# Fused split-area attention and layer-norm kernel: reworked waits in the sync engine's stack rebuild, a constant fill given to another engine, and an ordering wait around the softmax normaliser

A Trainium2 kernel in raw Bass, reviewed for correctness before it was run.

## The reference

~~~python
import numpy as np
import jax
import jax.numpy as jnp
def _softmax(x, axis=-1):
    return jax.nn.softmax(x, axis=axis)
def _gelu(x):
    return jax.nn.gelu(x, approximate=True)
def _silu(x):
    return jax.nn.silu(x)
def _sigmoid(x):
    return jax.nn.sigmoid(x)
def _layernorm(x, axis=-1, eps=1e-5):
    m = jnp.mean(x, axis=axis, keepdims=True)
    v = jnp.var(x, axis=axis, keepdims=True)
    return (x - m) / jnp.sqrt(v + eps)
def _scatter_add(tgt, idx, src, axis=0):
    return tgt.at[idx].add(src)
def _segment_sum(src, seg, n):
    return jax.ops.segment_sum(src, seg, n)
kernel_name = 'mk_conv_seq_d1_conv_nchw256_9dba5c'
def setup_inputs(seed: int = 0):
    np.random.seed(seed)
    _w = jnp.asarray
    def _rec_inputs():
        import jax
        import jax.numpy as jnp
        _gk = jax.random.key(seed)
        x = 7.22e-05 + 1 * jax.random.normal(jax.random.fold_in(_gk, 1), (8, 256, 64, 64), jnp.float32)
        return x
    x = _rec_inputs()
    def _L0_conv_setup():
        import jax, jax.numpy as jnp
        import numpy as np
        B, C, H, W = (8, 256, 64, 64)
        S = 2
        A = S * S
        NH = 8
        EPS = 1e-05
        key = jax.random.key(seed)
        ks = jax.random.split(key, 4)
        scale = 0.02
        return {'x': jax.random.normal(ks[0], (B, C, H, W), jnp.float32), 'W_in': jax.random.normal(ks[1], (A, 3 * C, C), jnp.float32) * scale, 'b_in': jnp.zeros((A, 3 * C), jnp.float32), 'W_out': jax.random.normal(ks[2], (A, C, C), jnp.float32) * scale, 'b_out': jnp.zeros((A, C), jnp.float32), 'gamma': jnp.ones((C,), jnp.float32), 'beta': jnp.zeros((C,), jnp.float32)}
    _L0_conv_all = _L0_conv_setup()
    _L0_conv_in = {k: v for k, v in _L0_conv_all.items() if k in ('W_in', 'b_in', 'W_out', 'b_out', 'gamma', 'beta', )}
    del _L0_conv_all
    return {
        "x": x,
        "L0_conv_W_in": _L0_conv_in["W_in"],
        "L0_conv_b_in": _L0_conv_in["b_in"],
        "L0_conv_W_out": _L0_conv_in["W_out"],
        "L0_conv_b_out": _L0_conv_in["b_out"],
        "L0_conv_gamma": _L0_conv_in["gamma"],
        "L0_conv_beta": _L0_conv_in["beta"],
    }
def reference(x, L0_conv_W_in, L0_conv_b_in, L0_conv_W_out, L0_conv_b_out, L0_conv_gamma, L0_conv_beta):
    import jax
    import jax.numpy as jnp
    def _L0_conv_ref(x, W_in, b_in, W_out, b_out, gamma, beta):
        import jax, jax.numpy as jnp
        import numpy as np
        B, C, H, W = (8, 256, 64, 64)
        S = 2
        A = S * S
        NH = 8
        EPS = 1e-05
        b, c, h, w = x.shape
        ah, aw = (h // S, w // S)
        L = ah * aw
        dh = c // NH
        xa = x.reshape(b, c, S, ah, S, aw).transpose(0, 2, 4, 3, 5, 1).reshape(b, A, L, c)
        qkv = jnp.einsum('balc,adc->bald', xa, W_in) + b_in[None, :, None, :]
        q, k, v = jnp.split(qkv, 3, axis=-1)
        q = q.reshape(b, A, L, NH, dh)
        k = k.reshape(b, A, L, NH, dh)
        v = v.reshape(b, A, L, NH, dh)
        scale = jnp.asarray(dh, x.dtype) ** (-0.5)
        scores = jnp.einsum('balhd,bamhd->bahlm', q * scale, k)
        attn = jax.nn.softmax(scores, axis=-1)
        o = jnp.einsum('bahlm,bamhd->balhd', attn, v).reshape(b, A, L, c)
        o = jnp.einsum('balc,adc->bald', o, W_out) + b_out[None, :, None, :]
        y = o + xa
        mu = jnp.mean(y, axis=-1, keepdims=True)
        var = jnp.mean((y - mu) ** 2, axis=-1, keepdims=True)
        y = (y - mu) * jax.lax.rsqrt(var + EPS) * gamma + beta
        out = y.reshape(b, S, S, ah, aw, c).transpose(0, 5, 1, 3, 2, 4).reshape(b, c, h, w)
        return out
    def _gn(v, G=32, eps=1e-5):
        B_, C_, H_, W_ = v.shape
        g = v.reshape(B_, G, C_ // G, H_, W_)
        m = jnp.mean(g, axis=(2, 3, 4), keepdims=True)
        s = jnp.var(g, axis=(2, 3, 4), keepdims=True)
        return ((g - m) / jnp.sqrt(s + eps)).reshape(v.shape)
    def _ln_c(v, eps=1e-6):
        m = jnp.mean(v, axis=1, keepdims=True)
        s = jnp.var(v, axis=1, keepdims=True)
        return (v - m) / jnp.sqrt(s + eps)
    def _ln_t(v, eps=1e-5):
        m = jnp.mean(v, axis=-1, keepdims=True)
        s = jnp.var(v, axis=-1, keepdims=True)
        return (v - m) / jnp.sqrt(s + eps)
    def _to_tokens(v):
        B_, C_, H_, W_ = v.shape
        return v.reshape(B_, C_, H_ * W_).transpose(0, 2, 1)
    def _from_tokens(t, like):
        B_, C_, H_, W_ = like.shape
        return t.transpose(0, 2, 1).reshape(B_, C_, H_, W_)
    x = _L0_conv_ref(x, L0_conv_W_in, L0_conv_b_in, L0_conv_W_out, L0_conv_b_out, L0_conv_gamma, L0_conv_beta)
    return x
_drawn_inputs = setup_inputs
def setup_inputs(seed=0):
    import zlib
    import numpy as np
    out = dict(_drawn_inputs(seed))
    spreads = {'L0_conv_b_in': (0.0, 0.1),
     'L0_conv_b_out': (0.0, 0.1),
     'L0_conv_gamma': (1.0, 0.2),
     'L0_conv_beta': (0.0, 0.1)}
    factors = {'L0_conv_W_in': 8.0}
    for name, (base, spread) in spreads.items():
        noise = np.random.default_rng([zlib.crc32(name.encode()), seed]).standard_normal(out[name].shape)
        drawn = base * np.exp(spread * noise) if base else spread * noise
        out[name] = jnp.asarray(drawn.astype(out[name].dtype))
    for name, factor in factors.items():
        out[name] = (out[name] * factor).astype(out[name].dtype)
    return out
~~~

## The kernel before

This version failed with a data race:

~~~text
RaceCondition: Serialization hazard (Pool instruction with Q7 core 6 writing SBUF partitions 96-111 then Pool instruction with Q7 core 0 writing SBUF partitions 96-111): the earlier instruction is Pool instruction #6 and engine Pool is only synchronized with Pool instructions through #4 when the current instruction issues; two Q7 cores both reading, or both writing, the same 16 SBUF partitions at the same time can corrupt data and hang the Pool engine (seen on trn2 hardware). Make the Pool engine wait for the earlier instruction's completion before it issues the current one.
Earlier instruction:
I-628 :  PL Memset out=[dt.float32@mean_w_set:[[128, 128], [1, 128]]] mode=Const constant=998244352  update:S[const_made]++1
Current instruction:
I-629 :  PL Memset out=[dt.float32@k_stack_set+786432:[[8192, 2], [1, 8192]]] mode=Const constant=1065353216  update:S[const_made]++1
~~~

~~~python
from contextlib import ExitStack
import concourse.bass as bass
from concourse import mybir
F32 = mybir.dt.float32
F32R = mybir.dt.float32r
ALU = mybir.AluOpType
ACT = mybir.ActivationFunctionType
BATCH, CHANNELS, HEIGHT, WIDTH = 8, 256, 64, 64
SPLIT = 2
AREAS = SPLIT * SPLIT
HEADS = 8
DH = CHANNELS // HEADS
TOKENS = HEIGHT * WIDTH // AREAS
PAIRS = AREAS * BATCH
EPS = 1e-5
SCALE = float(DH) ** -0.5
P = 128
CT = CHANNELS // P
HALF = TOKENS // 2
HPS = 2
STEPS = HEADS // HPS
KEYS = TOKENS // P
SLOTS = STEPS * KEYS
LEAD = 2
GROUPS = 8
PRING = 4
QROWS = 3 * DH
CROWS = 2
ROWS = QROWS + CROWS
PIECE = 128
class Pair:
    def __init__(self, reg, off):
        self.reg, self.off = reg, off
    def at(self, n, k):
        return self.off * n + k if self.reg is None else self.reg * (2 * n) + (self.off * n + k)
    def plus(self, k):
        return Pair(self.reg, self.off + k)
    def number(self):
        return self.off if self.reg is None else self.reg * 2 + self.off
LAST, CUR, NEXT = "last", "cur", "next"
FILL = [
    (2, "rowsum", 3, LAST),
    (5, "outproj", 0, LAST), (6, "outproj", 1, LAST), (6, "maxrow", 1, CUR),
    (7, "outproj", 2, LAST), (8, "outproj", 3, LAST),
    (9, "mean", 0, LAST), (10, "rowsum", 0, CUR), (11, "mean", 1, LAST),
    (12, "var", 0, LAST), (13, "var", 1, LAST),
    (14, "qk", 0, NEXT), (14, "maxrow", 2, CUR), (15, "qk", 1, NEXT), (16, "qk", 2, NEXT),
    (17, "qk", 3, NEXT), (18, "rowsum", 1, CUR),
    (19, "v", 0, NEXT), (20, "v", 1, NEXT), (21, "v", 2, NEXT), (22, "v", 3, NEXT),
    (22, "maxrow", 3, CUR),
    (23, "qk", 4, NEXT), (24, "qk", 5, NEXT), (25, "qk", 6, NEXT), (26, "rowsum", 2, CUR),
    (27, "qk", 7, NEXT), (30, "maxrow", 0, NEXT),
]
def fills(has):
    return [f for f in FILL if f[3] in has]
class Turn:
    def __init__(self, pair, parity, has):
        self.pair, self.parity, self.has = pair, parity, has
        self.fill = fills(has)
    def filled(self, kind, index):
        n = [(k, i) for _, k, i, _ in self.fill].index((kind, index))
        first = len(fills((NEXT,)))
        second = first + len(fills((CUR, NEXT)))
        full = len(FILL)
        if self.pair.reg is None:
            p = self.pair.off
            if p < 0:
                return n
            if p == 0:
                return first + n
            if p == PAIRS:
                return second + (PAIRS - 2) * full + len(fills((LAST, CUR))) + n
        return self.pair.at(full, second - full + n)
    def whose(self, name):
        return self.pair.plus({LAST: -1, CUR: 0, NEXT: 1}[name])
def turns(engine, emit):
    emit(Turn(Pair(None, -1), 1, (NEXT,)))
    emit(Turn(Pair(None, 0), 0, (CUR, NEXT)))
    with engine.Fori(0, PAIRS // 2 - 1) as i:
        emit(Turn(Pair(i, 1), 1, (LAST, CUR, NEXT)))
        emit(Turn(Pair(i, 2), 0, (LAST, CUR, NEXT)))
    emit(Turn(Pair(None, PAIRS - 1), 1, (LAST, CUR)))
    emit(Turn(Pair(None, PAIRS), 0, (LAST,)))
def max_groups(turn, u):
    v = u + LEAD
    step, group = v // KEYS + 1, v % KEYS
    pair, whose = (turn.pair, CUR) if step < STEPS else (turn.pair.plus(1), NEXT)
    return pair, step % STEPS, group, whose in turn.has
def build(nc, x, w_in, b_qk, b_v, w_out, b_out, gamma, beta, ident_in, out):
    with ExitStack() as ctx:
        def sb(name, shape, dt=F32):
            return ctx.enter_context(nc.sbuf_tensor(name, shape, dt))
        def sem(name):
            return ctx.enter_context(nc.semaphore(name))
        q_stack = sb("q_stack", [P, STEPS, HPS, TOKENS], F32R)
        k_stack = sb("k_stack", [P, STEPS, HPS, TOKENS], F32R)
        parts = sb("parts", [P, 2, 2, TOKENS], F32R)
        x_in = sb("x_in", [P, CT, TOKENS])
        y = sb("y", [P, CT, TOKENS])
        v = sb("v", [P, 2, KEYS, CHANNELS])
        probs = sb("probs", [P, PRING, HPS * TOKENS])
        psum_of_p = sb("psum_of_p", [P, 2, HPS * TOKENS])
        attn = sb("attn", [P, CT, TOKENS])
        o_step = sb("o_step", [P, HALF])
        inv_sum = sb("inv_sum", [P, HALF])
        square = sb("square", [P, CT, HALF])
        rstd = sb("rstd", [P, TOKENS])
        wi = sb("wi", [P, CT, 3 * CHANNELS])
        bqk = sb("bqk", [P, 2 * CT])
        bv = sb("bv", [P, CHANNELS])
        wo = sb("wo", [P, CT, CHANNELS])
        bo = sb("bo", [P, CT])
        gb = sb("gb", [P, 2, CT])
        ident = sb("ident", [P, P])
        ones = sb("ones", [P, DH])
        mean_w = sb("mean_w", [P, P])
        chunk_max = sb("chunk_max", [P, HPS * KEYS, 2])
        row_max = sb("row_max", [P, HPS * KEYS])
        neg_max = sb("neg_max", [P, CROWS, HPS * KEYS], F32R)
        max_rows = sb("max_rows", [CROWS * HPS * KEYS, P], F32R)
        ps_s = ctx.enter_context(nc.psum_tensor("ps_s", [P, HPS, TOKENS], F32))
        ps_m = ctx.enter_context(nc.psum_tensor("ps_m", [P, 2, HALF], F32))
        ps_o = ctx.enter_context(nc.psum_tensor("ps_o", [P, HALF], F32))
        ps_x = ctx.enter_context(nc.psum_tensor("ps_x", [P, HALF], F32))
        const_made = sem("const_made")
        const_loaded = sem("const_loaded")
        x_loaded = sem("x_loaded")
        wo_loaded = sem("wo_loaded")
        res_loaded = sem("res_loaded")
        built = [sem(f"built{s}") for s in range(STEPS)]
        crows_loaded = sem("crows_loaded")
        o_moved = sem("o_moved")
        out_stored = sem("out_stored")
        scores_done = sem("scores_done")
        exp_done = sem("exp_done")
        pv_done = sem("pv_done")
        chunk_done = sem("chunk_done")
        chunk_maxed = sem("chunk_maxed")
        max_split = sem("max_split")
        summed = sem("summed")
        x_filled = sem("x_filled")
        x_freed = sem("x_freed")
        qk_hi = sem("qk_hi")
        o_copied = sem("o_copied")
        o_normed = sem("o_normed")
        sq_done = sem("sq_done")
        rstd_done = sem("rstd_done")
        sqrt_done = sem("sqrt_done")
        y_scaled = sem("y_scaled")
        y_final = sem("y_final")
        N_X, N_WO, N_RES, N_BUILT, N_CROWS, N_OMOVED = 64, 32, 16, 192, 64 * STEPS, 64 * STEPS
        N_S = N_E = 2 * SLOTS
        N_CHUNK = 4 * GROUPS * STEPS
        N_SPLIT, N_SUM = 3 * STEPS, (KEYS - 2) * STEPS
        block = ctx.enter_context(nc.Block())
        @block.sync
        def _(sp):
            def load_x(pair):
                n = pair.number()
                one = bass.ds(n, 1)
                area = bass.ds(n // BATCH, 1)
                sp.dma_start(x_in[:, :, :], x[one].rearrange("a t p n -> p (a t) n")).then_inc(x_loaded, 16)
                sp.dma_start(wi[:, :, :], w_in[area].rearrange("a t p n -> p (a t) n")).then_inc(x_loaded, 16)
                sp.dma_start(bqk[:, :], b_qk[area].rearrange("a p n -> (a p) n")).then_inc(x_loaded, 16)
                sp.dma_start(bv[:, :], b_v[area].partition_broadcast(P).rearrange("p a n -> p (a n)")
                             ).then_inc(x_loaded, 16)
            def value(v):
                return v if isinstance(v, int) else sp.snap(v)
            def build_stack(turn, pair, step, filled):
                filled, scored = value(filled), value(pair.plus(-1).at(N_S, 2 * KEYS * (step + 1)))
                sp.wait_ge(x_freed, filled)
                if pair.reg is not None or pair.off > 0:
                    sp.wait_ge(scores_done, scored)
                for hh in range(HPS):
                    r = DH * ((step * HPS + hh) % 4)
                    for stack, qk, rows in ((q_stack, 0, (0, 0, 1)), (k_stack, 1, (0, 1, 0))):
                        for i, hilo in enumerate(rows):
                            sp.dma_start(stack[DH * i:DH * (i + 1), step, hh, :].bitcast(F32),
                                         parts[r:r + DH, qk, hilo, :].bitcast(F32)).then_inc(built[step], 16)
            def load_crows(turn, pair, step, whose):
                sp.wait_ge(x_freed, turn.filled("maxrow", step) + 1)
                for hh in range(HPS):
                    for part in range(CROWS):
                        r = (part * HPS + hh) * KEYS
                        sp.dma_start(q_stack[QROWS + part:QROWS + part + 1, step, hh, :].bitcast(F32)
                                     .rearrange("o (k n) -> o k n", k=KEYS),
                                     max_rows[r:r + KEYS, :].bitcast(F32)).then_inc(crows_loaded, 16)
            def move_o(turn, pair, step):
                sp.wait_ge(o_normed, pair.at(STEPS, step + 1))
                for hh in range(HPS):
                    r = DH * ((step * HPS + hh) % 4)
                    for lh in range(2):
                        s = DH * (2 * hh + lh)
                        sp.dma_start(attn[r:r + DH, step // 2, lh * HALF:(lh + 1) * HALF],
                                     o_step[s:s + DH, :]).then_inc(o_moved, 16)
            def load_wo(turn, pair):
                area = bass.ds(value(pair.number() // BATCH), 1)
                if LAST in turn.has:
                    sp.wait_ge(x_freed, turn.filled("outproj", 3) + 1)
                sp.dma_start(wo[:, :, :], w_out[area].rearrange("a t p n -> p (a t) n")).then_inc(wo_loaded, 16)
                sp.dma_start(bo[:, :], b_out[area].rearrange("a p n -> (a p) n")).then_inc(wo_loaded, 16)
            sp.dma_start(ident[:, :], ident_in).then_inc(const_loaded, 16)
            sp.dma_start(gb[:, 0, :], gamma).then_inc(const_loaded, 16)
            sp.dma_start(gb[:, 1, :], beta).then_inc(const_loaded, 16)
            load_x(Pair(None, 0))
            def emit(turn):
                p, nxt, last = turn.pair, turn.pair.plus(1), turn.pair.plus(-1)
                if CUR in turn.has:
                    if turn.pair.reg is None and turn.pair.off == 0:
                        filled = turn.filled("maxrow", 1)
                    else:
                        filled = turn.filled("rowsum", 3) if LAST in turn.has else 0
                    build_stack(turn, p, 3, filled)
                    if NEXT in turn.has:
                        load_x(nxt)
                if LAST in turn.has:
                    move_o(turn, last, 3)
                if CUR in turn.has:
                    load_crows(turn, p, 1, CUR)
                    load_wo(turn, p)
                    move_o(turn, p, 0)
                    load_crows(turn, p, 2, CUR)
                if NEXT in turn.has:
                    for step in range(2):
                        build_stack(turn, nxt, step, turn.filled("qk", 3) + 1)
                if LAST in turn.has:
                    n = value(last.number())
                    sp.wait_ge(y_final, last.at(2 * CT, 2 * CT))
                    sp.dma_start(out[bass.ds(n, 1)].rearrange("a t p n -> p (a t) n"),
                                 y[:, :, :]).then_inc(out_stored, 16)
                if CUR in turn.has:
                    move_o(turn, p, 1)
                    load_crows(turn, p, 3, CUR)
                    n = value(p.number())
                    if LAST in turn.has:
                        sp.wait_ge(out_stored, last.at(16, 16))
                    sp.dma_start(y[:, :, :], x[bass.ds(n, 1)].rearrange("a t p n -> p (a t) n")
                                 ).then_inc(res_loaded, 16)
                    move_o(turn, p, 2)
                if NEXT in turn.has:
                    build_stack(turn, nxt, 2, turn.filled("qk", 7) + 1)
                    load_crows(turn, nxt, 0, NEXT)
            turns(sp, emit)
            sp.wait_ge(out_stored, 16 * PAIRS)
        @block.gpsimd
        def _(pool):
            pool.memset(ones[:, :], 1.0).then_inc(const_made, 1)
            pool.memset(mean_w[:, :], 1.0 / CHANNELS).then_inc(const_made, 1)
            pool.memset(k_stack[QROWS:ROWS, :, :, :].bitcast(F32), 1.0).then_inc(const_made, 1)
            def emit(turn):
                if CUR not in turn.has:
                    return
                p = turn.pair
                for s in range(STEPS):
                    acc = psum_of_p[:, s % 2, :]
                    if s >= 2:
                        pool.wait_ge(x_freed, turn.filled("rowsum", s - 2) + 1)
                    elif LAST in turn.has:
                        pool.wait_ge(pv_done, p.at(SLOTS, 0))
                        if s == 1:
                            pool.wait_ge(x_freed, turn.filled("rowsum", 3) + 1)
                        else:
                            pool.wait_ge(x_freed, turn.filled("rowsum", 3))
                    for t in range(1, KEYS - 1):
                        u = s * KEYS + t
                        pool.wait_ge(exp_done, p.at(N_E, 2 * (u + 1)))
                        first = probs[:, (u - 1) % PRING, :] if t == 1 else acc
                        if t > 1:
                            pool.wait_ge(summed, p.at(N_SUM, s * (KEYS - 2) + t - 1))
                        pool.tensor_tensor(acc, first, probs[:, u % PRING, :], ALU.add).then_inc(summed, 1)
            turns(pool, emit)
        @block.scalar
        def _(act):
            def fill_copies(turn, u):
                for slot, kind, i, whose in turn.fill:
                    if slot != u:
                        continue
                    n = turn.filled(kind, i)
                    pair = turn.whose(whose)
                    if kind == "qk":
                        m, half = i // 2, i % 2
                        hi = parts[:, m % 2, 0, half * HALF:(half + 1) * HALF]
                        act.wait_ge(x_filled, n + 1)
                        a, b = (0, 1) if i >= 4 else (2, 3)
                        if i >= 4:
                            act.wait_ge(built[0], pair.at(N_BUILT, N_BUILT))
                            act.wait_ge(built[1], pair.at(N_BUILT, N_BUILT))
                        elif CUR in turn.has:
                            act.wait_ge(built[2], pair.at(N_BUILT, 0))
                            act.wait_ge(built[3], pair.at(N_BUILT, 0))
                        act.activation(hi, ps_x[:, :], ACT.Identity, bias=bqk[:, m:m + 1]).then_inc(qk_hi, 1)
                    elif kind == "maxrow":
                        act.wait_ge(x_filled, n + 1)
                        if not (turn.pair.reg is None and turn.pair.off < 0):
                            before = pair.at(N_CROWS, 64 * i)
                            act.wait_ge(crows_loaded, before)
                        act.activation(max_rows[:, :], ps_x[0:CROWS * HPS * KEYS, 0:P], ACT.Copy
                                       ).then_inc(x_freed, 1)
                    elif kind == "mean":
                        act.wait_ge(x_freed, n + 1)
                        if i == 1:
                            act.wait_ge(x_filled, turn.filled("var", 0) + 1)
                        for m in range(CT):
                            act.activation(square[:, m, :], y[:, m, i * HALF:(i + 1) * HALF],
                                           ACT.Square).then_inc(sq_done, 1)
            def emit(turn):
                p, last = turn.pair, turn.pair.plus(-1)
                for u in range(SLOTS):
                    if CUR in turn.has:
                        for hh in range(HPS):
                            act.wait_ge(scores_done, p.at(N_S, 2 * u + hh + 1))
                            if u >= PRING or LAST in turn.has:
                                b = u - PRING
                                bs, bt = b // KEYS, b % KEYS
                                act.wait_ge(pv_done, p.at(SLOTS, b + 1))
                                if bt == KEYS - 1:
                                    act.wait_ge(x_filled, turn.filled("rowsum", bs % STEPS) + 1)
                                else:
                                    act.wait_ge(summed, p.at(N_SUM, bs * (KEYS - 2) + max(bt, 1)))
                            act.activation(probs[:, u % PRING, hh * TOKENS:(hh + 1) * TOKENS],
                                           ps_s[:, hh, :], ACT.Exp, scale=SCALE).then_inc(exp_done, 1)
                    if u % KEYS == 0 and ((u > 0 and CUR in turn.has) or (u == 0 and LAST in turn.has)):
                        act.wait_ge(pv_done, p.at(SLOTS, u))
                        s = u // KEYS
                        if not (turn.pair.reg is None and turn.pair.off == 0 and s == 1):
                            act.wait_ge(o_moved, p.at(N_OMOVED, 64 * (s - 1)))
                        act.activation(o_step[:, :], ps_o[:, :], ACT.Copy).then_inc(o_copied, 1)
                    if LAST in turn.has and u == 15:
                        act.wait_ge(rstd_done, last.at(2, 2))
                        act.activation(rstd[:, :], rstd[:, :], ACT.Sqrt).then_inc(sqrt_done, 1)
                    if LAST in turn.has and u in (17, 18):
                        half = u - 17
                        for m in range(CT):
                            act.wait_ge(y_scaled, last.at(2 * CT, half * CT + m + 1))
                            t = y[:, m, half * HALF:(half + 1) * HALF]
                            act.activation(t, t, ACT.Identity, bias=gb[:, 1, m:m + 1],
                                           scale=gb[:, 0, m:m + 1]).then_inc(y_final, 1)
                    fill_copies(turn, u)
            act.wait_ge(const_loaded, 48)
            turns(act, emit)
        @block.vector
        def _(dve):
            def fill_copies(turn, u):
                for slot, kind, i, whose in turn.fill:
                    if slot != u:
                        continue
                    n = turn.filled(kind, i)
                    pair = turn.whose(whose)
                    if kind == "rowsum":
                        dve.wait_ge(x_filled, n + 1)
                        for c in range(0, HALF, PIECE):
                            ins = dve.reciprocal(inv_sum[:, c:c + PIECE], ps_x[:, c:c + PIECE])
                        ins.then_inc(x_freed, 1)
                        dve.wait_ge(x_freed, n + 1)
                        dve.wait_ge(o_copied, pair.at(STEPS, i + 1))
                        dve.tensor_tensor(o_step[:, :], o_step[:, :], inv_sum[:, :], ALU.mult
                                          ).then_inc(o_normed, 1)
                    elif kind == "qk":
                        m, half = i // 2, i % 2
                        hi, lo = (parts[:, m % 2, j, half * HALF:(half + 1) * HALF] for j in range(2))
                        dve.wait_ge(qk_hi, pair.at(8, i + 1))
                        dve.scalar_tensor_tensor(out=lo, in0=ps_x[:, :], scalar=bqk[:, m:m + 1],
                                                 in1=hi.bitcast(F32), op0=ALU.add, op1=ALU.subtract
                                                 ).then_inc(x_freed, 1)
                    elif kind == "v":
                        dve.wait_ge(x_filled, n + 1)
                        par = 1 - turn.parity
                        for j in range(2):
                            ins = dve.tensor_tensor(v[:, par, 2 * i + j, :], ps_x[:, j * CHANNELS:(j + 1) * CHANNELS],
                                                    bv[:, :], ALU.add)
                        ins.then_inc(x_freed, 1)
                    elif kind == "outproj":
                        half, m = i // 2, i % 2
                        dve.wait_ge(x_filled, n + 1)
                        dve.wait_ge(res_loaded, pair.at(N_RES, N_RES))
                        t = y[:, m, half * HALF:(half + 1) * HALF]
                        dve.scalar_tensor_tensor(out=t, in0=ps_x[:, :], scalar=bo[:, m:m + 1], in1=t,
                                                 op0=ALU.add, op1=ALU.add).then_inc(x_freed, 1)
                    elif kind == "mean":
                        dve.wait_ge(x_filled, n + 1)
                        for m in range(CT):
                            t = y[:, m, i * HALF:(i + 1) * HALF]
                            ins = dve.tensor_tensor(t, t, ps_x[:, :], ALU.subtract)
                        ins.then_inc(x_freed, 1)
                    elif kind == "var":
                        dve.wait_ge(x_filled, n + 1)
                        t = rstd[:, i * HALF:(i + 1) * HALF]
                        dve.tensor_scalar(t, ps_x[:, :], EPS, None, ALU.add).then_inc(x_freed, 1)
                        dve.wait_ge(x_freed, n + 1)
                        for c in range(0, HALF, PIECE):
                            ins = dve.reciprocal(t[:, c:c + PIECE], t[:, c:c + PIECE])
                        ins.then_inc(rstd_done, 1)
            def emit(turn):
                last = turn.pair.plus(-1)
                for u in range(SLOTS):
                    pair, step, group, exists = max_groups(turn, u)
                    if exists:
                        for i in range(4):
                            c = 4 * group + i
                            col = chunk_max[:, c // 2, c % 2:c % 2 + 1]
                            k = step * 4 * GROUPS + c
                            dve.wait_ge(chunk_done, pair.at(N_CHUNK, k + 1))
                            dve.tensor_reduce(col, ps_m[:, c % 2, :], mybir.AxisListType.X, ALU.max
                                              ).then_inc(chunk_maxed, 1)
                        if group == GROUPS - 1:
                            k = step * 3
                            dve.wait_ge(chunk_maxed, pair.at(N_CHUNK, (step + 1) * 4 * GROUPS))
                            dve.tensor_tensor(row_max[:, :], chunk_max[:, :, 0], chunk_max[:, :, 1],
                                              ALU.max).then_inc(max_split, 1)
                            dve.wait_ge(max_split, pair.at(N_SPLIT, k + 1))
                            if not (pair.reg is None and pair.off == 0 and step == 0):
                                dve.wait_ge(crows_loaded, pair.at(N_CROWS, 64 * step))
                            dve.tensor_scalar(neg_max[:, 0, :], row_max[:, :], -1.0, None, ALU.mult
                                              ).then_inc(max_split, 1)
                            dve.wait_ge(max_split, pair.at(N_SPLIT, k + 2))
                            dve.scalar_tensor_tensor(out=neg_max[:, 1, :], in0=row_max[:, :], scalar=-1.0,
                                                     in1=neg_max[:, 0, :].bitcast(F32), op0=ALU.mult,
                                                     op1=ALU.subtract).then_inc(max_split, 1)
                    fill_copies(turn, u)
                    if LAST in turn.has and u in (16, 17):
                        half = u - 16
                        dve.wait_ge(sqrt_done, last.at(1, 1))
                        for m in range(CT):
                            t = y[:, m, half * HALF:(half + 1) * HALF]
                            dve.tensor_tensor(t, t, rstd[:, half * HALF:(half + 1) * HALF], ALU.mult
                                              ).then_inc(y_scaled, 1)
            turns(dve, emit)
        @block.tensor
        def _(pe):
            pe.wait_ge(const_loaded, 48)
            pe.wait_ge(const_made, 3)
            def scores(turn, u, hh):
                p, s, t = turn.pair, u // KEYS, u % KEYS
                if hh == 0 and t == 0:
                    pe.wait_ge(crows_loaded, p.at(N_CROWS, 64 * (s + 1)))
                if u > 0 or LAST in turn.has:
                    pe.wait_ge(exp_done, p.at(N_E, 2 * (u - 1) + hh + 1))
                for lh in range(2):
                    ins = pe.matmul(ps_s[:, hh, lh * HALF:(lh + 1) * HALF],
                                    k_stack[0:ROWS, s, hh, t * P:(t + 1) * P],
                                    q_stack[0:ROWS, s, hh, lh * HALF:(lh + 1) * HALF], start=True, stop=True)
                ins.then_inc(scores_done, 1)
            def max_chunks(turn, u, which):
                pair, step, group, exists = max_groups(turn, u)
                if not exists:
                    return
                if group == 0 and 0 in which:
                    pe.wait_ge(built[step], pair.at(N_BUILT, N_BUILT))
                for i in which:
                    c = 4 * group + i
                    hh, lt, mh = c // (2 * KEYS), c // 2 % KEYS, c % 2
                    k = step * 4 * GROUPS + c
                    if k >= 2 or not (pair.reg is None and pair.off == 0):
                        pe.wait_ge(chunk_maxed, pair.at(N_CHUNK, k - 1))
                    pe.matmul(ps_m[:, c % 2, :], q_stack[0:QROWS, step, hh, lt * P:(lt + 1) * P],
                              k_stack[0:QROWS, step, hh, mh * HALF:(mh + 1) * HALF],
                              start=True, stop=True).then_inc(chunk_done, 1)
            def weighted(pair, parity, u):
                s, t = u // KEYS, u % KEYS
                pe.wait_ge(exp_done, pair.at(N_E, 2 * (u + 1)))
                if t == 0 and not (pair.reg is None and pair.off == 0 and s == 0):
                    pe.wait_ge(o_copied, pair.at(STEPS, s))
                for hh in range(HPS):
                    h = s * HPS + hh
                    for lh in range(2):
                        j = 2 * hh + lh
                        ins = pe.matmul(ps_o[DH * j:DH * (j + 1), :], v[:, parity, t, h * DH:(h + 1) * DH],
                                        probs[:, u % PRING, j * HALF:(j + 1) * HALF],
                                        start=(t == 0), stop=(t == KEYS - 1), tile_position=(0, DH * j))
                ins.then_inc(pv_done, 1)
            def fill(turn, kind, i, whose):
                n = turn.filled(kind, i)
                pair = turn.whose(whose)
                if not (turn.pair.reg is None and turn.pair.off < 0 and turn.fill[0][1:3] == (kind, i)):
                    pe.wait_ge(x_freed, n)
                if kind == "rowsum":
                    pe.wait_ge(summed, pair.at(N_SUM, (i + 1) * (KEYS - 2)))
                    tail = probs[:, (KEYS * (i + 1) - 1) % PRING, :]
                    for src in (psum_of_p[:, i % 2, :], tail):
                        for j in range(4):
                            ins = pe.matmul(ps_x[DH * j:DH * (j + 1), :], ones[:, :],
                                            src[:, j * HALF:(j + 1) * HALF], start=(src is not tail),
                                            stop=(src is tail), tile_position=(0, DH * j))
                elif kind == "outproj":
                    half, m = i // 2, i % 2
                    pe.wait_ge(o_moved, pair.at(N_OMOVED, N_OMOVED))
                    pe.wait_ge(wo_loaded, pair.at(N_WO, N_WO))
                    for t in range(CT):
                        ins = pe.matmul(ps_x[:, :], wo[:, t, m * P:(m + 1) * P],
                                        attn[:, t, half * HALF:(half + 1) * HALF],
                                        start=(t == 0), stop=(t == CT - 1))
                elif kind == "mean":
                    for t in range(CT):
                        ins = pe.matmul(ps_x[:, :], mean_w[:, :], y[:, t, i * HALF:(i + 1) * HALF],
                                        start=(t == 0), stop=(t == CT - 1))
                elif kind == "var":
                    pe.wait_ge(sq_done, pair.at(2 * CT, (i + 1) * CT))
                    for t in range(CT):
                        ins = pe.matmul(ps_x[:, :], mean_w[:, :], square[:, t, :],
                                        start=(t == 0), stop=(t == CT - 1))
                elif kind == "qk":
                    m, half = i // 2, i % 2
                    col = (m % 2) * CHANNELS + (m // 2) * P
                    pe.wait_ge(x_loaded, pair.at(N_X, N_X))
                    for t in range(CT):
                        ins = pe.matmul(ps_x[:, :], wi[:, t, col:col + P],
                                        x_in[:, t, half * HALF:(half + 1) * HALF],
                                        start=(t == 0), stop=(t == CT - 1))
                elif kind == "v":
                    for j in range(2):
                        kt = 2 * i + j
                        for t in range(CT):
                            ins = pe.matmul(ps_x[:, j * CHANNELS:(j + 1) * CHANNELS],
                                            x_in[:, t, kt * P:(kt + 1) * P], wi[:, t, 2 * CHANNELS:3 * CHANNELS],
                                            start=(t == 0), stop=(t == CT - 1))
                elif kind == "maxrow":
                    pe.wait_ge(max_split, pair.at(N_SPLIT, 3 * (i + 1)))
                    ins = pe.transpose(ps_x[0:CROWS * HPS * KEYS, 0:P],
                                       neg_max[:, :, :].rearrange("p a b -> p (a b)").bitcast(F32), ident[:, :])
                ins.then_inc(x_filled, 1)
            def emit(turn):
                p = turn.pair
                for u in range(SLOTS):
                    if CUR in turn.has:
                        scores(turn, u, 0)
                    max_chunks(turn, u, (0, 1))
                    if u > 0 and CUR in turn.has:
                        weighted(p, turn.parity, u - 1)
                    elif u == 0 and LAST in turn.has:
                        weighted(p.plus(-1), 1 - turn.parity, SLOTS - 1)
                    if CUR in turn.has:
                        scores(turn, u, 1)
                    max_chunks(turn, u, (2, 3))
                    for slot, kind, i, whose in turn.fill:
                        if slot == u:
                            fill(turn, kind, i, whose)
            turns(pe, emit)
_ORDER = ("x", "w_in", "b_qk", "b_v", "w_out", "b_out", "gamma", "beta", "ident")
def kernel(x, L0_conv_W_in, L0_conv_b_in, L0_conv_W_out, L0_conv_b_out, L0_conv_gamma, L0_conv_beta):
    import numpy as np
    import concourse.bacc as bacc
    from concourse.bass_utils import run_bass_kernel_spmd
    rows, cols = HEIGHT // SPLIT, WIDTH // SPLIT
    a = {}
    t = np.asarray(x).reshape(BATCH, CHANNELS, SPLIT, rows, SPLIT, cols).transpose(2, 4, 0, 1, 3, 5)
    a["x"] = t.reshape(PAIRS, CT, P, TOKENS)
    a["w_in"] = np.asarray(L0_conv_W_in).transpose(0, 2, 1).reshape(AREAS, CT, P, 3 * CHANNELS)
    b_in = np.asarray(L0_conv_b_in)
    a["b_qk"] = b_in[:, :2 * CHANNELS].reshape(AREAS, 2, CT, P).transpose(0, 3, 2, 1).reshape(AREAS, P, 2 * CT)
    a["b_v"] = b_in[:, 2 * CHANNELS:]
    a["w_out"] = np.asarray(L0_conv_W_out).transpose(0, 2, 1).reshape(AREAS, CT, P, CHANNELS)
    a["b_out"] = np.asarray(L0_conv_b_out).reshape(AREAS, CT, P).transpose(0, 2, 1)
    a["gamma"] = np.asarray(L0_conv_gamma).reshape(CT, P).T
    a["beta"] = np.asarray(L0_conv_beta).reshape(CT, P).T
    a["ident"] = np.eye(P, dtype=np.float32)
    a = {k: np.ascontiguousarray(v) for k, v in a.items()}
    nc = bacc.Bacc("TRN2", target_bir_lowering=False, num_devices=1)
    ins = [nc.dram_tensor(f"in_{k}", a[k].shape, F32, kind="ExternalInput").ap() for k in _ORDER]
    out = nc.dram_tensor("out_y", (PAIRS, CT, P, TOKENS), F32, kind="ExternalOutput").ap()
    build(nc, *ins, out)
    r = run_bass_kernel_spmd(nc, [{f"in_{k}": a[k] for k in _ORDER}], core_ids=[0])
    got = np.asarray(r.results[0]["out_y"]).reshape(SPLIT, SPLIT, BATCH, CHANNELS, rows, cols)
    return np.ascontiguousarray(got.transpose(2, 3, 0, 4, 1, 5)).reshape(BATCH, CHANNELS, HEIGHT, WIDTH)
~~~

## The change

The edit moves the fill of the two constant rows of `k_stack` off GpSimd, where it overlapped another fill from a different Q7 core, onto the Vector engine. It thins the sync engine's stream: `build_stack` no longer carries its own waits and no longer snaps values. Instead one `x_freed` or `scores_done` wait precedes each group of stack rebuilds, apart from step 3 in turn 0. A wait on `o_normed` is also added so that `inv_sum` is not rewritten while the previous normalisation may still be reading it.

~~~diff
--- before.py
+++ after.py
@@ -163,15 +163,9 @@
                 sp.dma_start(wi[:, :, :], w_in[area].rearrange("a t p n -> p (a t) n")).then_inc(x_loaded, 16)
                 sp.dma_start(bqk[:, :], b_qk[area].rearrange("a p n -> (a p) n")).then_inc(x_loaded, 16)
                 sp.dma_start(bv[:, :], b_v[area].partition_broadcast(P).rearrange("p a n -> p (a n)")
                              ).then_inc(x_loaded, 16)
-            def value(v):
-                return v if isinstance(v, int) else sp.snap(v)
-            def build_stack(turn, pair, step, filled):
-                filled, scored = value(filled), value(pair.plus(-1).at(N_S, 2 * KEYS * (step + 1)))
-                sp.wait_ge(x_freed, filled)
-                if pair.reg is not None or pair.off > 0:
-                    sp.wait_ge(scores_done, scored)
+            def build_stack(pair, step):
                 for hh in range(HPS):
                     r = DH * ((step * HPS + hh) % 4)
                     for stack, qk, rows in ((q_stack, 0, (0, 0, 1)), (k_stack, 1, (0, 1, 0))):
                         for i, hilo in enumerate(rows):
@@ -193,9 +187,9 @@
                         s = DH * (2 * hh + lh)
                         sp.dma_start(attn[r:r + DH, step // 2, lh * HALF:(lh + 1) * HALF],
                                      o_step[s:s + DH, :]).then_inc(o_moved, 16)
             def load_wo(turn, pair):
-                area = bass.ds(value(pair.number() // BATCH), 1)
+                area = bass.ds((pair.number() // BATCH), 1)
                 if LAST in turn.has:
                     sp.wait_ge(x_freed, turn.filled("outproj", 3) + 1)
                 sp.dma_start(wo[:, :, :], w_out[area].rearrange("a t p n -> p (a t) n")).then_inc(wo_loaded, 16)
                 sp.dma_start(bo[:, :], b_out[area].rearrange("a p n -> (a p) n")).then_inc(wo_loaded, 16)
@@ -205,13 +199,11 @@
             load_x(Pair(None, 0))
             def emit(turn):
                 p, nxt, last = turn.pair, turn.pair.plus(1), turn.pair.plus(-1)
                 if CUR in turn.has:
-                    if turn.pair.reg is None and turn.pair.off == 0:
-                        filled = turn.filled("maxrow", 1)
-                    else:
-                        filled = turn.filled("rowsum", 3) if LAST in turn.has else 0
-                    build_stack(turn, p, 3, filled)
+                    if LAST in turn.has:
+                        sp.wait_ge(scores_done, p.at(N_S, 0))
+                    build_stack(p, 3)
                     if NEXT in turn.has:
                         load_x(nxt)
                 if LAST in turn.has:
                     move_o(turn, last, 3)
@@ -220,34 +212,35 @@
                     load_wo(turn, p)
                     move_o(turn, p, 0)
                     load_crows(turn, p, 2, CUR)
                 if NEXT in turn.has:
+                    sp.wait_ge(x_freed, turn.filled("qk", 3) + 1)
                     for step in range(2):
-                        build_stack(turn, nxt, step, turn.filled("qk", 3) + 1)
+                        build_stack(nxt, step)
                 if LAST in turn.has:
-                    n = value(last.number())
+                    n = (last.number())
                     sp.wait_ge(y_final, last.at(2 * CT, 2 * CT))
                     sp.dma_start(out[bass.ds(n, 1)].rearrange("a t p n -> p (a t) n"),
                                  y[:, :, :]).then_inc(out_stored, 16)
                 if CUR in turn.has:
                     move_o(turn, p, 1)
                     load_crows(turn, p, 3, CUR)
-                    n = value(p.number())
+                    n = (p.number())
                     if LAST in turn.has:
                         sp.wait_ge(out_stored, last.at(16, 16))
                     sp.dma_start(y[:, :, :], x[bass.ds(n, 1)].rearrange("a t p n -> p (a t) n")
                                  ).then_inc(res_loaded, 16)
                     move_o(turn, p, 2)
                 if NEXT in turn.has:
-                    build_stack(turn, nxt, 2, turn.filled("qk", 7) + 1)
+                    sp.wait_ge(x_freed, turn.filled("qk", 7) + 1)
+                    build_stack(nxt, 2)
                     load_crows(turn, nxt, 0, NEXT)
             turns(sp, emit)
             sp.wait_ge(out_stored, 16 * PAIRS)
         @block.gpsimd
         def _(pool):
             pool.memset(ones[:, :], 1.0).then_inc(const_made, 1)
             pool.memset(mean_w[:, :], 1.0 / CHANNELS).then_inc(const_made, 1)
-            pool.memset(k_stack[QROWS:ROWS, :, :, :].bitcast(F32), 1.0).then_inc(const_made, 1)
             def emit(turn):
                 if CUR not in turn.has:
                     return
                 p = turn.pair
@@ -346,8 +339,10 @@
                         continue
                     n = turn.filled(kind, i)
                     pair = turn.whose(whose)
                     if kind == "rowsum":
+                        if not (pair.reg is None and pair.off == 0 and i == 0):
+                            dve.wait_ge(o_normed, pair.at(STEPS, i))
                         dve.wait_ge(x_filled, n + 1)
                         for c in range(0, HALF, PIECE):
                             ins = dve.reciprocal(inv_sum[:, c:c + PIECE], ps_x[:, c:c + PIECE])
                         ins.then_inc(x_freed, 1)
@@ -423,8 +418,9 @@
                         for m in range(CT):
                             t = y[:, m, half * HALF:(half + 1) * HALF]
                             dve.tensor_tensor(t, t, rstd[:, half * HALF:(half + 1) * HALF], ALU.mult
                                               ).then_inc(y_scaled, 1)
+            dve.memset(k_stack[QROWS:ROWS, :, :, :].bitcast(F32), 1.0).then_inc(const_made, 1)
             turns(dve, emit)
         @block.tensor
         def _(pe):
             pe.wait_ge(const_loaded, 48)
~~~

## The check

The check is the build for the chip, then a run in the instruction-level simulator with its race detector on. The run must end, and the outputs must be finite and agree with the reference within bounds. The ways it can end:

A. it passes
B. a data race: two accesses to the same memory (SBUF, PSUM or DRAM) that nothing orders, a PSUM bank conflict among them
C. a semaphore race: a wait that different increments can meet, or an increment or clear that is not ordered with a wait and can change what the wait sees
D. deadlock or hang: instructions wait on each other for ever, whether the build finds the cycle, the simulator stops, or the run times out
E. NaN or inf turns up in an output or on the way
F. wrong values: finite, but they differ from the reference by more than the check allows
G. a read of memory that was never written or still holds another tile's data, or an access out of bounds
H. the build refuses the kernel: no space, an operand or instruction that the hardware rules do not allow, or a check of the builder such as low-precision accumulation
I. the chip stops the program with an error

## The review, before the run

Indices below count fills inside a full turn of 28, with one `x_filled` and one `x_freed` per fill. PE waits `x_freed >= n` before fill n, so increments from ACT and DVE cannot overtake each other.

**Constant fills.** The two Pool memsets left, `ones` and `mean_w`, both start at partition 0, so each Q7 core keeps its own partitions. The second fill of the reported pair began at partition 96. `const_made` now gets two increments from Pool and one from DVE. Its only wait is `pe.wait_ge(const_made, 3)`, which needs all three. The DVE memset covers partitions 96–97, while the stack DMAs write 0–95.

**Stack rebuild without per-step waits (the least trusted place).** Each rebuild needs `parts` filled and the old readers of `q_stack`/`k_stack` finished.
- Steps 0 and 1 of the next pair wait for `turn.filled("qk", 3) + 1`. PE issues qk 3 at slot 17, after the scores of steps 0 and 1 (slots 0–15) and after step 1's max chunks (ended at slot 5). The chain is PE `x_filled`, ACT `qk_hi`, DVE `x_freed`, SP. PE completes matmuls in order, so the dropped `scores_done` wait is implied.
- Step 2 waits for qk 7, slot 27. Its scores end at slot 23.
- Step 3 waits `scores_done >= 64p`, which is the old value. Its `parts` data is covered because the previous turn ended with `load_crows(turn, nxt, 0, NEXT)`, which waits for maxrow 0, the last fill. Turn 0 has no earlier scores and gets the same cover from the prologue, at 13 fills.
- That maxrow wait also protects `x_in`, `wi`, `bqk` and `bv` when `load_x(nxt)` follows.

**`parts` reuse.** ACT waits `built[2]` and `built[3]` at 192(p+1) before qk 0–3 of the next pair. It waits `built[0]` and `built[1]` at 192(p+2) before qk 4–7. A step issues 12 DMAs of 16, which is 192.

**`inv_sum`.** The new wait is `o_normed >= 4*pair + i`, exactly the earlier normalisations, and is skipped for the very first. Those increments come from earlier DVE instructions, so it cannot block.

**Other DVE hazards.** `chunk_max` is covered by the `max_split` wait. `row_max` against the previous `neg_max` operation is covered because PE waits `max_split` at maxrow and DVE then waits later `chunk_done` values, even between turns −1 and 0. `rstd` is covered through `y_scaled` and later ACT or PE signals.

**Rings.** An exp into `probs[u % 4]` waits for `pv_done` of u−4 and for the matching Pool sum. When u−4 is a step's last key tile, it waits for rowsum instead; at u = 3, 11, 19, 27 the rowsum sits one slot earlier. `psum_of_p`, `o_step` (`o_moved`, 64 per step), `attn` and `max_rows` (`crows_loaded`, 64 per step) also match.

**PSUM.** 4 + 2 + 1 + 1 = 8 banks. The four concurrent groups in `ps_o` and `ps_x` sit in different quadrants, which the Trainium skill's PSUM page treats as independent zero regions.

**Deadlock.** SP's blocking order follows slots: 2, 6, 8, 10, 14, 17, 18, 22, 26, 27, 30. ACT at slot 11 waits for var 0 at PE slot 12, but the slot 11 exps PE needs are issued first. ACT at slot 23 needs `built[0]` and `built[1]`, issued after slot 17.

**Removed snaps.** `load_x` already used `bass.ds` on the unsnapped loop expression and its quotient, and the other engines wait on such expressions.

**Values.** The score rows give hi·hi + hi·lo + lo·hi. The two max rows against ones subtract the row maximum, so exp stays near or below one and each row sum near or above one. Bias columns, head rows and output layout agree with the reference. Rows 96–97 are written before any score reads them.

The remaining risk is a hazard hidden behind the earlier stop, or a detector that does not follow the long chain through `x_freed`.

A 74%, B 10%, C 3%, D 4%, E 1%, F 3%, G 1%, H 3%, I 1%.

Forecast: A

## The result

The version passed the check.

## Why

**The earlier stop is removed.** The tool message names two Pool fills: `mean_w`, where Q7 core 6 wrote partitions 96–111, and the two rows of `k_stack`, where core 0 wrote the same partitions. The second fill started at partition 96. It is now `dve.memset(k_stack[QROWS:ROWS, :, :, :].bitcast(F32), 1.0)`, and the Pool instructions that remain all start at partition 0 and cover 128.

`const_made` still collects three increments, two from Pool and one from Vector. `pe.wait_ge(const_made, 3)` needs all of them, so the order in which they arrive cannot matter. A wait for 2 could have passed without the `k_stack` fill. Later DMAs write `k_stack` only on rows 0–95.

**Steps 0 and 1 of the next pair.** SP now waits once, for `turn.filled("qk", 3) + 1`. That `x_freed` increment comes from the Vector write of `lo`, which follows ACT's write of `hi`, so all of `parts` is filled with the data of steps 0 and 1.

The same wait covers the old readers. PE issues qk 3 at slot 17, after the scores of slots 0–15, and the Trainium skill's TensorE page says matmuls complete in program order. Without the `+ 1`, the DMAs could read `parts` before the last `lo` was written.

**Step 2.** qk 7 is at slot 27 and the step's scores end at slot 23, so the same argument holds.

**Step 3.** `sp.wait_ge(scores_done, p.at(N_S, 0))` asks for 64p, which is every score of the earlier pairs. `parts` is ready because SP ended the previous turn in `load_crows(turn, nxt, 0, NEXT)`, behind maxrow 0, the last fill. Asking for `p.at(N_S, N_S)` would have hung. PE at slot 14 needs `built[3]` of pair p, and SP would be waiting for that pair's own scores before building it.

**Refilling `parts`.** ACT's waits on `built` match the DMA counts: 2 heads × 6 DMAs × 16 = 192 per step and pair.

**`inv_sum`.** The new wait is `dve.wait_ge(o_normed, pair.at(STEPS, i))`. In most trips the order already follows from other waits. Before rowsum i, PE has waited `o_copied`, ACT's copy waited `o_moved`, and that move waited `o_normed` of the step before.

The exception is rowsum 3 in the final turn, which has only `LAST`. There `weighted` for a new pair does not run, so PE reaches rowsum 3 without that `o_copied` wait. No other semaphore wait then ties the reciprocal to the multiply of step 2, which reads `inv_sum` on the same engine. The added wait closes it. It cannot block, because the increments it needs come from earlier Vector instructions.

**Completion.** SP's waits follow PE's slots in order (2, 6, 8, 10, 14, 17, 18, 22, 26, 27, 30), and the run ended.

**Values.** The stacks give hi·hi + hi·lo + lo·hi. Two rows against ones subtract the row maximum, so `Exp` gets arguments near or below zero and the reciprocal gets a sum near or above one.

**What the evidence does not settle.** The earlier run stopped at the Pool fills, so it says nothing about the rest of that version. With the new fill, no run keeps the old SP waits or leaves out the `o_normed` wait. Whether the detector would have reported the final-turn case is not run. The pass shows that the unsnapped expressions were accepted here, not whether the snaps did any harm.

## On a chip

A chip run is not shown, and the pass says nothing about time. The Trainium skill's page on ScalarE's activation LUTs gives `exp` a measured error of up to 165 ULP for inputs in [1, 2); whether the simulator models that error, or the chip's rounding of the `F32R` products, is not shown. The margin to the bounds on silicon is therefore open.

## The review in hindsight

The forecast was right. The deciding step was to treat each removed wait as a claim still to be proved: qk 3 at slot 17 against scores ending at slot 15, qk 7 at slot 27 against slot 23, and, for step 3, the last fill of the previous turn. It also named this stack rebuild as the least trusted place, which is where the change removed the most.

There is one gap. For `inv_sum` the review shows that the new wait counts "exactly the earlier normalisations" and cannot block, but not where it is needed. Following the `o_copied` and `o_moved` chain shows that only the final turn's rowsum 3 relies on it, since `weighted` for a new pair is skipped there. The conclusion is unaffected.

## What to carry to other kernels

When a change removes waits, name for each one the remaining wait that implies it, with the slot of the last old reader and of the instruction now waited for. Repeat this for the first and last trips of a software pipeline, where skipped work can remove a link of the chain. On GpSimd, compare the start partitions of neighbouring instructions: the failed run shows a fill starting at partition 96, written there by core 0, meeting core 6's share of a full-height fill. When an increment moves to another engine, check that the wait needs the full total.
